# A change to a kernel

A Trainium2 kernel in raw Bass. Each change is traced through the code before it is run; then its result is given, and at the end why.

## The inputs

From the reference program:

~~~python
kernel_name = 'mk_macaron_d1_jaxref_r8_edc369'
_drawn_inputs = setup_inputs
def setup_inputs(seed: int=0):
    np.random.seed(seed)
    _w = jnp.asarray
    def _L0_attn_setup():
        import jax, jax.numpy as jnp
        import numpy as np
        D_MODEL = 128
        NUM_HEADS = 16
        B, S = (1, 512)
        key = jax.random.key(seed)
        kx, kq, kk, kv, ko = jax.random.split(key, 5)
        std = (1.0 / D_MODEL) ** 0.5
        def trunc(k):
            return std * jax.random.truncated_normal(k, -3.0, 3.0, (D_MODEL, D_MODEL), dtype=jnp.float32)
        return {'x': jax.random.normal(kx, (B, S, D_MODEL), dtype=jnp.float32), 'W_Q': trunc(kq), 'W_K': trunc(kk), 'W_V': trunc(kv), 'W_O': trunc(ko)}
    _L0_attn_in = _L0_attn_setup()
    def _L0_ffn_setup():
        import jax, jax.numpy as jnp
        import numpy as np
        NUM_EXPERTS = 8
        TOP_K = 2
        def _swiglu(x, w1, w2, w3):
            return jax.nn.silu(x @ w1) * (x @ w3) @ w2
        key = jax.random.key(seed)
        ks = jax.random.split(key, 9)
        B, S, D, H, E = (1, 128, 128, 128, NUM_EXPERTS)
        std = 0.02
        return {'x': jax.random.normal(ks[0], (B, S, D), jnp.float32), 'router_w': jax.random.normal(ks[1], (D, E), jnp.float32) * std, 'expert_bias': jnp.zeros((E,), jnp.float32), 'w1': jax.random.normal(ks[2], (E, D, H), jnp.float32) * std, 'w2': jax.random.normal(ks[3], (E, H, D), jnp.float32) * std, 'w3': jax.random.normal(ks[4], (E, D, H), jnp.float32) * std, 'sw1': jax.random.normal(ks[5], (D, H), jnp.float32) * std, 'sw2': jax.random.normal(ks[6], (H, D), jnp.float32) * std, 'sw3': jax.random.normal(ks[7], (D, H), jnp.float32) * std}
    _L0_ffn_in = _L0_ffn_setup()
    _d = {'L0_attn_x': _L0_attn_in['x'], 'L0_attn_W_Q': _L0_attn_in['W_Q'], 'L0_attn_W_K': _L0_attn_in['W_K'], 'L0_attn_W_V': _L0_attn_in['W_V'], 'L0_attn_W_O': _L0_attn_in['W_O'], 'L0_ffn_router_w': _L0_ffn_in['router_w'], 'L0_ffn_expert_bias': _L0_ffn_in['expert_bias'], 'L0_ffn_w1': _L0_ffn_in['w1'], 'L0_ffn_w2': _L0_ffn_in['w2'], 'L0_ffn_w3': _L0_ffn_in['w3'], 'L0_ffn_sw1': _L0_ffn_in['sw1'], 'L0_ffn_sw2': _L0_ffn_in['sw2'], 'L0_ffn_sw3': _L0_ffn_in['sw3']}
    _x0 = _d['L0_attn_x']
    _d['L0_attn_x'] = jax.random.normal(jax.random.fold_in(jax.random.key(seed), 1), (32, 256, 128), dtype=_x0.dtype)
    del _x0
    return _d
def setup_inputs(seed=0):
    import zlib
    import numpy as np
    out = dict(_drawn_inputs(seed))
    spreads = {'L0_ffn_expert_bias': (0.0, 0.8)}
    factors = {'L0_ffn_router_w': 8.0,
     'L0_ffn_w1': 8.0,
     'L0_ffn_w2': 8.0,
     'L0_ffn_w3': 8.0,
     'L0_ffn_sw1': 8.0,
     'L0_ffn_sw2': 8.0,
     'L0_ffn_sw3': 8.0}
    for name, (base, spread) in spreads.items():
        noise = np.random.default_rng([zlib.crc32(name.encode()), seed]).standard_normal(out[name].shape)
        drawn = base * np.exp(spread * noise) if base else spread * noise
        out[name] = jnp.asarray(drawn.astype(out[name].dtype))
    for name, factor in factors.items():
        out[name] = (out[name] * factor).astype(out[name].dtype)
    return out
~~~

## The kernel

This version passes the check below. Parts that the changes do not touch are left out, as marked.

~~~python
from contextlib import ExitStack
import concourse.bass as bass
from concourse import mybir
ALU = mybir.AluOpType
ACT = mybir.ActivationFunctionType
AX = mybir.AxisListType
F32 = mybir.dt.float32
F16 = mybir.dt.float16
BF16 = mybir.dt.bfloat16
P = 128
SEQ = 256
TILES = 4
CHUNK = TILES * P
CHUNKS = 32 * SEQ // CHUNK
EXPERTS = 8
STEPS = EXPERTS + 1
LAG = 3
LN_EPS = 1e-5
HEADS = 16
HEAD = P // HEADS
GROUPS = 4
ROWS = P // GROUPS
MAX_ROW = 3 * HEAD
SCALE = float(HEAD) ** -0.5
UNITS = 4
FAR = 1e30
GATE_PARTS = (0, 2, 7, 12, 17, 20)
GATE_STEPS = GATE_PARTS[-1]
DMA = 16
def run_pairs(eng, chunk):
    chunk(0, 0)
    chunk(1, 1)
    with eng.Fori(1, CHUNKS // 2 - 1) as pair:
        chunk(pair * 2, 0)
        chunk(pair * 2 + 1, 1)
    chunk(CHUNKS - 2, 0)
    chunk(CHUNKS - 1, 1)
def is_first(c):
    return isinstance(c, int) and c == 0
def is_last(c):
    return isinstance(c, int) and c == CHUNKS - 1
def exists(c):
    return not isinstance(c, int) or 0 <= c < CHUNKS
def wait_count(eng, sem, value):
    if not isinstance(value, int) or value > 0:
        eng.wait_ge(sem, value)
LN_STEPS = 2 * TILES
def norm_stats(dve, nc, c, x, buf, step, scaled):
    base = c * LN_STEPS
    wait_count(dve, scaled, c)
    for t in range(TILES):
        nc.vector.bn_stats(buf["stats"][:, t, :], x[:, c * TILES + t, :]).then_inc(step, 1)
    dve.wait_ge(step, base + TILES)
    nc.vector.memset(buf["spare"][:, :], 0.0)
    for t in range(TILES):
        nc.vector.bn_aggr(buf["moments"][:, t, :], buf["stats"][:, t, :]).then_inc(step, 1)
def norm_root(pool, nc, c, buf, step, rooted):
    pool.wait_ge(step, (c + 1) * LN_STEPS)
    nc.gpsimd.tensor_tensor(buf["var_eps"][:, :], buf["moments"][:, :, 1], buf["eps"][:, :], ALU.add).then_inc(rooted, 1)
    pool.wait_ge(rooted, 2 * c + 1)
    nc.gpsimd.tensor_tensor(buf["rstd"][:, :], buf["var_eps"][:, :], buf["power"][:, :], ALU.pow).then_inc(rooted, 1)
def norm_scale(dve, nc, c, x, buf, rooted, scaled):
    dve.wait_ge(rooted, 2 * c + 2)
    for t in range(TILES):
        last = nc.vector.tensor_scalar(buf["xn"][:, t, :], x[:, c * TILES + t, :], buf["moments"][:, t, 0:1],
                                       buf["rstd"][:, t:t + 1], ALU.subtract, ALU.mult)
    last.then_inc(scaled, 1)
def ffn_phase(nc, x, consts, w, phase, x_dram, out):
    with ExitStack() as ctx:
        def sb(name, shape, dt):
            return ctx.enter_context(nc.sbuf_tensor(f"{name}_{phase}", shape, dt))
        def bank(name):
            return ctx.enter_context(nc.psum_tensor(f"{name}_{phase}", [P, CHUNK], F32))
        def sem(name):
            return ctx.enter_context(nc.semaphore(f"{name}_{phase}"))
# ... lines 76 to 129 left out
            def norm(c, slot):
                if x_dram is not None:
                    dve.wait_ge(x_loaded[slot], ((c - slot) // 2 + 1) * DMA if isinstance(c, int)
                                else (c - slot) * (DMA // 2) + DMA)
                norm_stats(dve, nc, c, x, buf, ln_step, ln_done)
            def scale(c):
                wait_count(dve, xt_done, c)
                norm_scale(dve, nc, c, x, buf, ln_rooted, ln_done)
            def split_x(c, slot):
                dve.wait_ge(xhi_done, c + 1)
                nc.vector.tensor_tensor(xt_lo[slot][:, :], t_bank[:, :], xt_hi[slot][:, :],
                                        ALU.subtract).then_inc(xlo_done, 1)
# ... lines 142 to 146 left out
                def then(ins):
                    done[0] += 1
                    ins.then_inc(gate_step, 1)
                    if done[0] < last:
                        dve.wait_ge(gate_step, c * GATE_STEPS + done[0])
                def wide(v):
                    return v[:, :].unsqueeze(2).to_broadcast([P, TILES, EXPERTS])
# ... lines 154 to 210 left out
            def residual(c):
                dve.wait_ge(y_tok_done, c + 1)
                nc.vector.tensor_tensor(x[:, bass.ds(c * TILES, TILES), :], x[:, bass.ds(c * TILES, TILES), :],
                                        t_bank[:, :].rearrange("p (t d) -> p t d", d=P), ALU.add).then_inc(x_added, 1)
# ... lines 215 to 237 left out
        def _(pe):
            def turn_x(c):
                pe.wait_ge(ln_done, c + 1)
                wait_count(pe, x_added, c - 2)
                for t in range(TILES):
                    last = nc.tensor.transpose(t_bank[:, t * P:(t + 1) * P], xn[:, t, :], ident[:, :])
                last.then_inc(xt_done, 1)
            def router(c, slot):
                pe.wait_ge(xhi_done, c + 1)
                pe.wait_ge(xlo_done, c + 1)
                wait_count(pe, gate_t_done, c)
                for t in range(TILES):
                    tile = slice(t * P, (t + 1) * P)
                    pairs = ((xt_hi, w["router_hi"]), (xt_hi, w["router_lo"]), (xt_lo, w["router_hi"]))
                    for i, (xs, ws) in enumerate(pairs):
                        last = nc.tensor.matmul(logits[:, t, :], xs[slot][:, tile], ws[:, :],
                                                start=(i == 0), stop=(i == 2))
                last.then_inc(logits_done, 1)
            def turn_gates(c):
                pe.wait_ge(gates_done, c + 1)
                for t in range(TILES):
                    last = nc.tensor.transpose(gate_tp[:, t * P:(t + 1) * P], gate_parts[:, t, :],
                                               consts["ident16"][:, :])
                last.then_inc(gate_tp_done, 1)
            def up(c, slot, e):
                n, k = c * STEPS + e, (slot + e) % 2
                if e == 0:
                    pe.wait_ge(xhi_done, c + 1)
                    pe.wait_ge(xlo_done, c + 1)
                for dst, name, free, done in ((a_bank, "w1", silu_done, a_done), (b_bank, "w3", prod_done, b_done)):
                    wait_count(pe, free, n - 1)
                    pairs = ((w[name + "_hi"], xt_hi), (w[name + "_lo"], xt_hi), (w[name + "_hi"], xt_lo))
                    for i, (ws, xs) in enumerate(pairs):
                        last = nc.tensor.matmul(dst[k][:, :], ws[:, e, :], xs[slot][:, :], start=(i == 0), stop=(i == 2))
                    last.then_inc(done, 1)
            def spread_gate(c, slot, e):
                if e == 1:
                    pe.wait_ge(gate_t_done, c + 1)
                wait_count(pe, h_done, c * EXPERTS + e - 1)
                nc.tensor.matmul(gate_bank[:, :], select_gate[:, e - 1, :], gate_t[slot][:, :],
                                 start=True, stop=True).then_inc(gate_b_done, 1)
            def down(c, slot, e):
                n, k = c * STEPS + e, e % 3
                pe.wait_ge(hhi_done, n + 1)
                pe.wait_ge(hlo_done, n + 1)
                if e == 0:
                    wait_count(pe, yt_done, c)
                pairs = ((w["w2_hi"], h_hi), (w["w2_lo"], h_hi), (w["w2_hi"], h_lo))
                for i, (ws, hs) in enumerate(pairs):
                    last = nc.tensor.matmul(y_bank[:, :], ws[:, e, :], hs[k][:, :],
                                            start=(e == 0 and i == 0), stop=(e == STEPS - 1 and i == 2))
                last.then_inc(w2_done, 1)
            def turn_y(c):
                pe.wait_ge(yt_done, c + 1)
                pe.wait_ge(xlo_done, min(c + 2, CHUNKS) if isinstance(c, int) else c + 2)
                for t in range(TILES):
                    last = nc.tensor.transpose(t_bank[:, t * P:(t + 1) * P], yt[:, t * P:(t + 1) * P], ident[:, :])
                last.then_inc(y_tok_done, 1)
            def chunk(c, slot):
                for e in range(STEPS):
                    up(c, slot, e)
                    if e > 0:
                        spread_gate(c, slot, e)
                    if e == 0 and not is_last(c):
                        turn_x(c + 1)
                    if e >= LAG:
                        down(c, slot, e - LAG)
                    elif not is_first(c):
                        down(c - 1, 1 - slot, STEPS - LAG + e)
                    if e == 1 and not is_last(c):
                        router(c + 1, 1 - slot)
                    if e == 4 and not is_first(c):
                        turn_y(c - 1)
                    if e == 7 and not is_last(c):
                        turn_gates(c + 1)
            turn_x(0)
# ... lines 314 to 320 left out
        def _(act):
            def split_x(c, slot):
                act.wait_ge(xt_done, c + 1)
                wait_count(act, b_done, (c - 1) * STEPS)
                nc.scalar.activation(xt_hi[slot][:, :], t_bank[:, :], ACT.Copy).then_inc(xhi_done, 1)
            def expd(c):
                act.wait_ge(gate_step, c * GATE_STEPS + GATE_PARTS[1])
                nc.scalar.activation(g["expd"][:, :, :], g["shifted"][:, :, :], ACT.Exp).then_inc(expd_done, 1)
            def take_gates(c, slot):
                act.wait_ge(gate_tp_done, c + 1)
                wait_count(act, gate_b_done, (c - 1) * EXPERTS)
                nc.scalar.activation(gate_t[slot][:, :], gate_tp, ACT.Copy).then_inc(gate_t_done, 1)
            def silu_a(c, slot, e):
                n, k = c * STEPS + e, (slot + e) % 2
                act.wait_ge(a_done, n + 1)
                wait_count(act, prod_done, n - 1)
                nc.scalar.activation(silu[k][:, :], a_bank[k][:, :], ACT.Silu).then_inc(silu_done, 1)
            def split_h(c, slot, e):
                n, k = c * STEPS + e, e % 3
                if e == 0:
                    act.wait_ge(prod_done, n + 1)
                else:
                    act.wait_ge(h_done, c * EXPERTS + e)
                wait_count(act, w2_done, n - 2)
                wait_count(act, hlo_done, n - 2)
                nc.scalar.activation(h_hi[k][:, :], h[k][:, :], ACT.Copy).then_inc(hhi_done, 1)
            def take_y(c):
                act.wait_ge(w2_done, (c + 1) * STEPS)
                wait_count(act, y_tok_done, c)
                nc.scalar.activation(yt[:, :], y_bank[:, :], ACT.Copy, scale=0.5).then_inc(yt_done, 1)
            def chunk(c, slot):
                for e in range(STEPS):
                    silu_a(c, slot, e)
                    if e == 0 and not is_last(c):
                        split_x(c + 1, 1 - slot)
                    if e > 0:
                        split_h(c, slot, e - 1)
                    elif not is_first(c):
                        split_h(c - 1, 1 - slot, STEPS - 1)
                    if e == 3 and not is_first(c):
                        take_y(c - 1)
                    if e == 3 and not is_last(c):
                        expd(c + 1)
                    if e == 8 and not is_last(c):
                        take_gates(c + 1, 1 - slot)
            split_x(0, 0)
# ... lines 367 to 372 left out
        def _(pool):
            def low_part(c, e):
                n, k = c * STEPS + e, e % 3
                pool.wait_ge(hhi_done, n + 1)
                wait_count(pool, w2_done, n - 2)
                nc.gpsimd.tensor_tensor(h_lo[k][:, :], h[k][:, :], h_hi[k][:, :], ALU.subtract).then_inc(hlo_done, 1)
            def chunk(c, slot):
                for e in range(STEPS):
                    low_part(c, e)
                    if e == 5 and exists(c + 2):
                        norm_root(pool, nc, c + 2, buf, ln_step, ln_rooted)
            norm_root(pool, nc, 0, buf, ln_step, ln_rooted)
            norm_root(pool, nc, 1, buf, ln_step, ln_rooted)
            run_pairs(pool, chunk)
def split_weights(nc, consts, w, ffn, attn, bias, router):
    with ExitStack() as ctx:
        def sb(name, shape, dt):
            return ctx.enter_context(nc.sbuf_tensor(name, shape, dt))
        def sem(name):
            return ctx.enter_context(nc.semaphore(name))
# ... lines 393 to 395 left out
        turned_bank = ctx.enter_context(nc.psum_tensor("turned_bank", [P, 4 * P], F32))
# ... lines 397 to 403 left out
        def _(sp):
            for n in names:
                shared, routed = ffn[n]
                sp.dma_start(raw[n][:, 0, :], shared).then_inc(loaded, DMA)
                sp.dma_start(raw[n][:, 1:STEPS, :], routed.rearrange("e d h -> d e h")).then_inc(loaded, DMA)
            sp.dma_start(raw_router[:, :], router).then_inc(loaded, DMA)
            sp.dma_start(consts["bias"][:, :], bias.rearrange("(a e) -> a e", a=1).to_broadcast([P, EXPERTS])
                         ).then_inc(loaded, DMA)
            for n in attn:
                sp.dma_start(raw_attn[n][:, :], attn[n]).then_inc(loaded, DMA)
            sp.wait_ge(loaded, loads * DMA)
        @block.gpsimd
        def _(pool):
            nc.gpsimd.memset(zeros[:, :], 0.0).then_inc(zeroed, 1)
            pool.wait_ge(zeroed, 1)
            nc.gpsimd.affine_select(out=consts["ident"][:, :], in_=zeros[:, :], compare_op=ALU.not_equal, fill=1.0,
                                    base=0, pattern=[[-1, P]], channel_multiplier=1).then_inc(ident_done, 1)
            nc.gpsimd.affine_select(out=consts["causal"][:, :], in_=zeros[:, :], compare_op=ALU.is_ge, fill=-FAR,
                                    base=0, pattern=[[-1, P]], channel_multiplier=1).then_inc(tables, 1)
            nc.gpsimd.memset(consts["eps"][:, :], LN_EPS).then_inc(tables, 1)
            nc.gpsimd.memset(consts["power"][:, :], -0.5).then_inc(tables, 1)
            for e in range(EXPERTS):
                nc.gpsimd.memset(consts["order"][:, e:e + 1], float(EXPERTS - e)).then_inc(tables, 1)
        @block.tensor
        def _(pe):
            pe.wait_ge(loaded, loads * DMA)
            pe.wait_ge(ident_done, 1)
            for i, n in enumerate(attn):
                last = nc.tensor.transpose(turned_bank[:, i * P:(i + 1) * P], raw_attn[n][:, :], consts["ident"][:, :])
            last.then_inc(turned, 1)
        @block.scalar
        def _(act):
            act.wait_ge(loaded, loads * DMA)
            for n in names:
                nc.scalar.activation(w[n + "_hi"][:, :, :], raw[n][:, :, :], ACT.Copy).then_inc(hi_done, 1)
            nc.scalar.activation(w["router_hi"][:, :], raw_router[:, :], ACT.Copy).then_inc(hi_done, 1)
            act.wait_ge(turned, 1)
            nc.scalar.activation(w["attn_hi"][:, :, :], turned_bank[:, :].rearrange("p (i n) -> p i n", n=P),
                                 ACT.Copy).then_inc(hi_done, 1)
        @block.vector
        def _(dve):
            dve.wait_ge(ident_done, 1)
            ident = consts["ident"]
            nc.vector.tensor_copy(consts["ident16"][:, :], ident[:, :]).then_inc(tables, 1)
            nc.vector.tensor_copy(consts["ident_b"][:, :], ident[:, :]).then_inc(tables, 1)
            K = 2 * EXPERTS
# ... lines 450 to 461 left out
            nc.vector.tensor_tensor(w["attn_lo"][:, :, :], turned_bank[:, :].rearrange("p (i n) -> p i n", n=P),
                                    w["attn_hi"][:, :, :], ALU.subtract).then_inc(lo_done, 1)
            select_heads(nc, consts, tables)
def select_heads(nc, consts, tables):
    ident = consts["ident"][:, :].rearrange("p (g j d) -> p g j d", g=GROUPS, j=UNITS)
    for name, places in (("sel_q_hi", (0, 1)), ("sel_q_lo", (2,)), ("sel_k_hi", (0, 2)), ("sel_k_lo", (1,))):
        table = consts[name][:, :, :].rearrange("p g (j r) -> p g j r", r=ROWS)
        for place in range(ROWS // HEAD):
            dst = table[:, :, :, place * HEAD:(place + 1) * HEAD]
            if place in places:
                nc.vector.tensor_copy(dst, ident).then_inc(tables, 1)
            else:
                nc.vector.tensor_scalar(dst, ident, 0.0, None, ALU.mult).then_inc(tables, 1)
    nc.vector.tensor_reduce(consts["max_row"][:, :], consts["ident"][:, MAX_ROW:P:ROWS], AX.X,
                            ALU.add).then_inc(tables, 1)
JOBS = ["q", "k", "o10", "o11", "Q00", "K00", "y1", "Q01", "K01", "z1", "m10", "m11",
        "Q10", "K10", "o00", "o01", "Q11", "K11", "y0", "v", "z0", "x", "m00", "m01"]
SHIFT = {n: -2 if n == "x" else -1 if n in ("m00", "m01") or n[0] in "qkQKv" else 1 if n in ("o10", "o11", "y1", "z1")
         else 0 for n in JOBS}
def jobs_of(turn):
    return [n for n in JOBS if exists(turn - SHIFT[n])]
def job_at(c, name):
    if isinstance(c, int):
        turn = c + SHIFT[name]
        n = sum(len(jobs_of(t)) for t in range(-2, turn)) + jobs_of(turn).index(name)
        return n % 2, n // 2
    n = sum(len(jobs_of(t)) for t in range(-2, 1)) + (SHIFT[name] - 1) * len(JOBS) + JOBS.index(name)
    return n % 2, c * (len(JOBS) // 2) + n // 2
JOBS_BEHIND = ((("q", "k"), ("o10", "o11", "Q00", "K00"), ("y1", "Q01", "K01"), ("z1",)),
               (("Q10", "K10"), ("o00", "o01", "Q11", "K11"), ("y0", "v"), ("z0", "x")))
def attention_phase(nc, x, consts, w):
    with ExitStack() as ctx:
        def sb(name, shape, dt):
            return ctx.enter_context(nc.sbuf_tensor(f"{name}_at", shape, dt))
        def bank(name):
            return ctx.enter_context(nc.psum_tensor(f"{name}_at", [P, CHUNK], F32))
        def sem(name):
            return ctx.enter_context(nc.semaphore(f"{name}_at"))
        ident, ident16 = consts["ident"], consts["ident16"]
        buf = {
            "stats": sb("stats", [P, TILES, 6], F32), "moments": sb("moments", [P, TILES, 2], F32),
            "rstd": sb("rstd", [P, TILES], F32), "var_eps": sb("var_eps", [P, TILES], F32), "power": consts["power"],
            "eps": consts["eps"], "spare": sb("spare", [P, 1], F32),
            "xn": sb("xn", [P, TILES, P], F32),
        }
        xn = buf["xn"]
        xt_hi, xt_lo = sb("xt_hi", [P, CHUNK], F16), sb("xt_lo", [P, CHUNK], F16)
        part = {n: sb(n, [P, CHUNK], F16) for n in ("q_hi", "q_lo", "k_hi", "k_lo")}
        q_pack = [sb(f"q_pack{s}", [P, GROUPS, CHUNK], F16) for s in range(2)]
        k_pack = [sb(f"k_pack{s}", [P, GROUPS, CHUNK], F16) for s in range(2)]
        v_ones = [sb(f"v_ones{s}", [P, TILES, HEADS, ROWS], F32) for s in range(2)]
        neg_max = sb("neg_max", [P, 2, GROUPS, UNITS, ROWS], F16)
        probs = [sb(f"probs{s}", [P, 3, CHUNK], F32) for s in range(2)]
        o_t = [sb(f"o_t{s}", [P, UNITS, SEQ], F32) for s in range(2)]
        inv = sb("inv", [P, 2, UNITS, GROUPS], F32)
        y = sb("y", [P, 2, P], F32)
        yt_hi, yt_lo = sb("yt_hi", [P, SEQ], F16), sb("yt_lo", [P, SEQ], F16)
        score_bank = [bank(f"score{s}") for s in range(2)]
        prob_bank = [bank(f"prob{i}") for i in range(3)]
        o_bank = bank("o")
        job_bank = [bank(f"job{s}") for s in range(2)]
        job_written = [sem(f"job_written{s}") for s in range(2)]
        job_taken = [sem(f"job_taken{s}") for s in range(2)]
        ln_step, ln_rooted, ln_done, buffers_set = (sem(n) for n in ("ln_step", "ln_rooted", "ln_done", "buffers_set"))
        xhi_done, qkhi_done, yhi_done, inv_done = (sem(n) for n in ("xhi_done", "qkhi_done", "yhi_done", "inv_done"))
        mask_begun = sem("mask_begun")
        scored, max_done = sem("scored"), sem("max_done")
        st_done, exp_done, masked, pv_done, o_done = (
            sem(n) for n in ("st_done", "exp_done", "masked", "pv_done", "o_done"))
        block = ctx.enter_context(nc.Block())
        def take(eng, c, name):
            k, before = job_at(c, name)
            eng.wait_ge(job_written[k], before + 1)
            return job_bank[k], job_taken[k]
        def wait_taken(eng, c, name):
            k, before = job_at(c, name)
            eng.wait_ge(job_taken[k], before + 1)
        def packed(pack, name):
            b, half = int(name[1]), int(name[2])
            return pack[:, 2 * half:2 * half + 2, b * SEQ:(b + 1) * SEQ]
        def unit_rows(j):
            return slice(ROWS * j, ROWS * (j + 1))
        def turn_jobs(do, c, slot, names):
            for name in names:
                if exists(c - SHIFT[name]):
                    do(c - SHIFT[name], (slot - SHIFT[name]) % 2, name)
        @block.tensor
        def _(pe):
            def begin(c, name):
                k, before = job_at(c, name)
                wait_count(pe, job_taken[k], before)
                return job_bank[k], job_written[k]
            def product(dst, pairs):
                for n, (stationary, moving) in enumerate(pairs):
                    last = nc.tensor.matmul(dst, stationary, moving, start=(n == 0), stop=(n == 2))
                return last
            w_hi, w_lo = w["attn_hi"], w["attn_lo"]
            def job(c, slot, name):
                kind = name[0]
                if kind == "x":
                    pe.wait_ge(ln_done, c + 1)
                    dst, done = begin(c, name)
                    for t in range(TILES):
                        last = nc.tensor.transpose(dst[:, t * P:(t + 1) * P], xn[:, t, :], ident[:, :])
                elif kind in "qk":
                    wait_taken(pe, c, "x")
                    dst, done = begin(c, name)
                    i = "qk".index(kind)
                    last = product(dst[:, :], ((w_hi[:, i, :], xt_hi[:, :]), (w_lo[:, i, :], xt_hi[:, :]),
                                               (w_hi[:, i, :], xt_lo[:, :])))
                elif kind in "QK":
                    m, b, half = kind.lower(), int(name[1]), int(name[2])
                    wait_taken(pe, c, m)
                    dst, done = begin(c, name)
                    tokens = slice(b * SEQ, (b + 1) * SEQ)
                    for i in range(2):
                        tile = dst[:, i * SEQ:(i + 1) * SEQ]
                        nc.tensor.matmul(tile, consts[f"sel_{m}_hi"][:, 2 * half + i, :], part[m + "_hi"][:, tokens],
                                         start=True, stop=False)
                        last = nc.tensor.matmul(tile, consts[f"sel_{m}_lo"][:, 2 * half + i, :],
                                                part[m + "_lo"][:, tokens], start=False, stop=True)
                elif kind == "v":
                    dst, done = begin(c, name)
                    for t in range(TILES):
                        tile = slice(t * P, (t + 1) * P)
                        last = product(dst[:, tile], ((xt_hi[:, tile], w_hi[:, 2, :]), (xt_hi[:, tile], w_lo[:, 2, :]),
                                                      (xt_lo[:, tile], w_hi[:, 2, :])))
                elif kind == "o":
                    b, t = int(name[1]), int(name[2])
                    pe.wait_ge(o_done, c * 2 * UNITS + (b + 1) * UNITS)
                    dst, done = begin(c, name)
                    for j in range(UNITS):
                        last = nc.tensor.transpose(dst[:, j * P:(j + 1) * P], o_t[b][:, j, t * P:(t + 1) * P],
                                                   ident[:, :])
                elif kind == "y":
                    b = int(name[1])
                    wait_taken(pe, c, f"o{b}0")
                    wait_taken(pe, c, f"o{b}1")
                    dst, done = begin(c, name)
                    for t in range(2):
                        last = nc.tensor.transpose(dst[:, t * P:(t + 1) * P], y[:, t, :], ident[:, :])
                elif kind == "z":
                    wait_taken(pe, c, "y" + name[1])
                    dst, done = begin(c, name)
                    for t in range(2):
                        tile = slice(t * P, (t + 1) * P)
                        last = product(dst[:, tile], ((yt_hi[:, tile], w_hi[:, 3, :]), (yt_hi[:, tile], w_lo[:, 3, :]),
                                                      (yt_lo[:, tile], w_hi[:, 3, :])))
                elif kind == "m":
                    b, t = int(name[1]), int(name[2])
                    pe.wait_ge(max_done, c * 24 + (b + 1) * 12)
                    dst, done = begin(c, name)
                    for g in range(GROUPS):
                        last = nc.tensor.matmul(dst[:, g * P:(g + 1) * P],
                                                neg_max[:, t, g, :, :].rearrange("p j r -> p (j r)"), ident16[:, :],
                                                start=True, stop=True)
                last.then_inc(done, 1)
            def scores(c, slot, b, j):
                if j == 0:
                    wait_taken(pe, c, f"Q{b}1")
                    wait_taken(pe, c, f"K{b}1")
                rows, first = unit_rows(j), b * SEQ
                for i in range(3):
                    n = c * 24 + b * 12 + 3 * j + i
                    wait_count(pe, max_done, n - 1)
                    dst = score_bank[(3 * j + i) % 2]
                    groups = range(GROUPS) if i == 0 else range(2 * i - 2, 2 * i)
                    keys = P if i == 0 else SEQ
                    view = dst[:, :].rearrange("p (h k) -> p h k", k=keys)
                    nc.tensor.matmul(view[:, :, keys - P:keys], consts["ident_b"][:, :],
                                     consts["causal"][:, :].unsqueeze(1).to_broadcast([P, len(groups), P]),
                                     start=True, stop=False, skip_group_check=True)
                    q0 = first + (0 if i == 0 else P)
                    for h, g in enumerate(groups):
                        last = nc.tensor.matmul(view[:, h, :], q_pack[slot][rows, g, q0:q0 + P],
                                                k_pack[slot][rows, g, first:first + keys], start=False,
                                                stop=(h == len(groups) - 1), skip_group_check=True)
                    last.then_inc(scored, 1)
            def scores_t(c, slot, b, j):
                rows, first = unit_rows(j), b * SEQ
                unit = c * 2 * UNITS + b * UNITS + j
                if j == 0:
                    wait_taken(pe, c, f"m{b}0")
                    wait_taken(pe, c, f"m{b}1")
                for i in range(3):
                    wait_count(pe, exp_done, unit * 3 - 2 + i)
                    pe.wait_ge(buffers_set, 1)
                    keys = slice(first, first + P) if i < 2 else slice(first + P, first + SEQ)
                    queries = slice(keys.start, first + SEQ)
                    width = queries.stop - queries.start
                    for h, g in enumerate(range(2 * i, 2 * i + 2) if i < 2 else range(GROUPS)):
                        last = nc.tensor.matmul(prob_bank[i][:, h * width:(h + 1) * width],
                                                k_pack[slot][rows, g, keys], q_pack[slot][rows, g, queries],
                                                start=True, stop=True)
                    last.then_inc(st_done, 1)
            def weigh(c, slot, b, j):
                unit = c * 2 * UNITS + b * UNITS + j
                if j == 0 and b == 0:
                    wait_taken(pe, c, "v")
                pe.wait_ge(masked, unit * 2 + 2)
                wait_count(pe, o_done, unit)
                for t in range(2):
                    for g in range(GROUPS):
                        src = (probs[j % 2][:, g // 2, (g % 2) * SEQ:(g % 2 + 1) * SEQ] if t == 0
                               else probs[j % 2][:, 2, g * P:(g + 1) * P])
                        last = nc.tensor.matmul(o_bank[g * ROWS:(g + 1) * ROWS, t * P:SEQ],
                                                v_ones[slot][:, 2 * b + t, GROUPS * g + j, :], src,
                                                start=(t == 0), stop=(t == 1), skip_group_check=True)
                last.then_inc(pv_done, 1)
            def turn(c, slot):
                for b in range(2):
                    for j in range(UNITS):
                        scores_t(c, slot, b, j)
                        if b == 0:
                            scores(c, slot, 1, j)
                        elif exists(c + 1):
                            scores(c + 1, 1 - slot, 0, j)
                        if j > 0:
                            weigh(c, slot, b, j - 1)
                        elif b == 1:
                            weigh(c, slot, 0, UNITS - 1)
                        elif exists(c - 1):
                            weigh(c - 1, 1 - slot, 1, UNITS - 1)
                        turn_jobs(job, c, slot, JOBS_BEHIND[b][j])
                    turn_jobs(job, c, slot, ("m10", "m11") if b == 0 else ("m00", "m01"))
            turn_jobs(job, -2, 0, ("x",))
            turn_jobs(job, -1, 1, JOBS[:-3])
            turn_jobs(job, -1, 1, ("x",))
            for j in range(UNITS):
                scores(0, 0, 0, j)
            turn_jobs(job, -1, 1, ("m00", "m01"))
            run_pairs(pe, turn)
            weigh(CHUNKS - 1, 1, 1, UNITS - 1)
            turn_jobs(job, CHUNKS, 0, JOBS)
        @block.vector
        def _(dve):
            def norm(c):
                norm_stats(dve, nc, c, x, buf, ln_step, ln_done)
            def scale(c):
                if not is_first(c):
                    wait_taken(dve, c - 1, "x")
                norm_scale(dve, nc, c, x, buf, ln_rooted, ln_done)
            def job(c, slot, name):
                kind = name[0]
                if kind in "Kv":
                    return
                src, done = take(dve, c, name)
                if kind == "x":
                    dve.wait_ge(xhi_done, c + 1)
                    last = nc.vector.tensor_tensor(xt_lo[:, :], src[:, :], xt_hi[:, :], ALU.subtract)
                elif kind in "qk":
                    dve.wait_ge(qkhi_done, c * 2 + (1 if kind == "q" else 2))
                    last = nc.vector.tensor_tensor(part[kind + "_lo"][:, :], src[:, :], part[kind + "_hi"][:, :],
                                                   ALU.subtract)
                elif kind == "Q":
                    wait_count(dve, st_done, (c - 1) * 6 * UNITS)
                    last = nc.vector.tensor_copy(packed(q_pack[slot], name),
                                                 src[:, :].rearrange("p (g n) -> p g n", n=SEQ))
                elif kind == "m":
                    first = int(name[1]) * SEQ + int(name[2]) * P
                    q = q_pack[slot][:, :, first:first + P]
                    last = nc.vector.tensor_tensor(q, src[:, :].rearrange("p (g q) -> p g q", q=P), q, ALU.add)
                elif kind == "o":
                    b, t = int(name[1]), int(name[2])
                    o = src[:, :].rearrange("p (j g r) -> p j g r", j=UNITS, r=ROWS)
                    nc.vector.reciprocal(inv[:, t, :, :], o[:, :, :, HEAD]).then_inc(inv_done, 1)
                    dve.wait_ge(inv_done, c * 4 + 2 * b + t + 1)
                    last = nc.vector.tensor_tensor(y[:, t, :].rearrange("p (g j d) -> p j g d", j=UNITS, d=HEAD),
                                                   o[:, :, :, 0:HEAD],
                                                   inv[:, t, :, :].unsqueeze(3).to_broadcast([P, UNITS, GROUPS, HEAD]),
                                                   ALU.mult)
                elif kind == "y":
                    dve.wait_ge(yhi_done, c * 2 + int(name[1]) + 1)
                    last = nc.vector.tensor_tensor(yt_lo[:, :], src[:, 0:SEQ], yt_hi[:, :], ALU.subtract)
                elif kind == "z":
                    rows = x[:, bass.ds(c * TILES + 2 * int(name[1]), 2), :]
                    last = nc.vector.tensor_tensor(rows, rows, src[:, 0:SEQ].rearrange("p (t d) -> p t d", d=P),
                                                   ALU.add)
                last.then_inc(done, 1)
            def maxima(c, b, j):
                for i in range(3):
                    n = c * 24 + b * 12 + 3 * j + i
                    dve.wait_ge(scored, n + 1)
                    src = score_bank[(3 * j + i) % 2][:, :].rearrange("p (h k) -> p h k", k=P if i == 0 else SEQ)
                    dst = (neg_max[:, 0, :, j, MAX_ROW] if i == 0 else neg_max[:, 1, 2 * i - 2:2 * i, j, MAX_ROW])
                    nc.vector.tensor_reduce(dst, src, AX.X, ALU.max, negate=True).then_inc(max_done, 1)
            def turn(c, slot):
                for b in range(2):
                    for j in range(UNITS):
                        if b == 0:
                            maxima(c, 1, j)
                        elif exists(c + 1):
                            maxima(c + 1, 0, j)
                        if b == 1 and j == 1 and exists(c + 2):
                            norm(c + 2)
                        if b == 1 and j == 2 and exists(c + 2):
                            scale(c + 2)
                        turn_jobs(job, c, slot, JOBS_BEHIND[b][j])
                    turn_jobs(job, c, slot, ("m10", "m11") if b == 0 else ("m00", "m01"))
            nc.vector.memset(neg_max[:, :, :, :, :].rearrange("p a b c d -> p (a b c d)"), 0.0)
            for s in range(2):
                v = v_ones[s][:, :, :, :].rearrange("p t h r -> p (t h) r")
                nc.vector.memset(v[:, :, HEAD + 1:ROWS], 0.0)
                last = nc.vector.memset(v[:, :, HEAD:HEAD + 1], 1.0)
            last.then_inc(buffers_set, 1)
            norm(0)
            scale(0)
            turn_jobs(job, -2, 0, ("x",))
            turn_jobs(job, -1, 1, JOBS[:-3])
            norm(1)
            scale(1)
            turn_jobs(job, -1, 1, ("x",))
            dve.wait_ge(buffers_set, 1)
            for j in range(UNITS):
                maxima(0, 0, j)
            turn_jobs(job, -1, 1, ("m00", "m01"))
            run_pairs(dve, turn)
            turn_jobs(job, CHUNKS, 0, JOBS)
        @block.scalar
        def _(act):
            def job(c, slot, name):
                kind = name[0]
                if kind in "Qmoz":
                    return
                if kind == "y":
                    b = int(name[1])
                    if b == 1:
                        wait_taken(act, c, "z0")
                    elif not is_first(c):
                        wait_taken(act, c - 1, "z1")
                src, done = take(act, c, name)
                if kind == "x":
                    nc.scalar.activation(xt_hi[:, :], src[:, :], ACT.Copy).then_inc(xhi_done, 1)
                elif kind in "qk":
                    nc.scalar.activation(part[kind + "_hi"][:, :], src[:, :], ACT.Copy).then_inc(qkhi_done, 1)
                elif kind == "K":
                    nc.scalar.activation(packed(k_pack[slot], name), src[:, :].rearrange("p (g n) -> p g n", n=SEQ),
                                         ACT.Identity, bias=consts["max_row"][:, :]).then_inc(done, 1)
                elif kind == "v":
                    nc.scalar.activation(v_ones[slot][:, :, :, 0:HEAD],
                                         src[:, :].rearrange("p (t h d) -> p t h d", t=TILES, d=HEAD),
                                         ACT.Copy).then_inc(done, 1)
                elif kind == "y":
                    nc.scalar.activation(yt_hi[:, :], src[:, 0:SEQ], ACT.Copy).then_inc(yhi_done, 1)
            def exponents(c, b, j):
                unit = c * 2 * UNITS + b * UNITS + j
                for i in range(3):
                    act.wait_ge(st_done, unit * 3 + i + 1)
                    if i == 0:
                        wait_count(act, pv_done, unit - 1)
                    nc.scalar.activation(probs[j % 2][:, i, :], prob_bank[i][:, :], ACT.Exp,
                                         scale=SCALE).then_inc(exp_done, 1)
            def take_o(c, b, j):
                unit = c * 2 * UNITS + b * UNITS + j
                act.wait_ge(pv_done, unit + 1)
                nc.scalar.activation(o_t[b][:, j, :], o_bank[:, 0:SEQ], ACT.Copy).then_inc(o_done, 1)
            def turn(c, slot):
                for b in range(2):
                    for j in range(UNITS):
                        exponents(c, b, j)
                        if j > 0:
                            take_o(c, b, j - 1)
                        elif b == 1:
                            take_o(c, 0, UNITS - 1)
                        elif exists(c - 1):
                            take_o(c - 1, 1, UNITS - 1)
                        turn_jobs(job, c, slot, JOBS_BEHIND[b][j])
            act.wait_ge(buffers_set, 1)
            turn_jobs(job, -2, 0, ("x",))
            turn_jobs(job, -1, 1, JOBS[:-3])
            turn_jobs(job, -1, 1, ("x",))
            run_pairs(act, turn)
            take_o(CHUNKS - 1, 1, UNITS - 1)
            turn_jobs(job, CHUNKS, 0, JOBS)
        @block.gpsimd
        def _(pool):
            def mask(c, b, j):
                unit = c * 2 * UNITS + b * UNITS + j
                for i in range(2):
                    pool.wait_ge(exp_done, unit * 3 + 2 + i)
                    pool.sem_inc(mask_begun, 1)
                    p = (probs[j % 2][:, 0:2, :].rearrange("p i (h q) -> p (i h) q", q=SEQ)[:, :, 0:P] if i == 0
                         else probs[j % 2][:, 2, :].rearrange("p (h q) -> p h q", q=P))
                    nc.gpsimd.affine_select(out=p, in_=p, compare_op=ALU.is_ge, fill=0.0, base=0,
                                            pattern=[[0, GROUPS], [1, P]], channel_multiplier=-1).then_inc(masked, 1)
            def turn(c, slot):
                for b in range(2):
                    for j in range(UNITS):
                        mask(c, b, j)
                        if b == 1 and j == 1 and exists(c + 2):
                            norm_root(pool, nc, c + 2, buf, ln_step, ln_rooted)
            norm_root(pool, nc, 0, buf, ln_step, ln_rooted)
            norm_root(pool, nc, 1, buf, ln_step, ln_rooted)
            run_pairs(pool, turn)
def macaron_kernel(nc, L0_attn_x, L0_attn_W_Q, L0_attn_W_K, L0_attn_W_V, L0_attn_W_O, L0_ffn_router_w,
                   L0_ffn_expert_bias, L0_ffn_w1, L0_ffn_w2, L0_ffn_w3, L0_ffn_sw1, L0_ffn_sw2, L0_ffn_sw3, out):
    with ExitStack() as ctx:
        def sb(name, shape, dt):
            return ctx.enter_context(nc.sbuf_tensor(name, shape, dt))
        x = sb("x", [P, CHUNKS * TILES, P], F32)
        consts = {
            "ident": sb("ident", [P, P], F32), "ident16": sb("ident16", [P, P], F16),
            "ident_b": sb("ident_b", [P, P], BF16), "causal": sb("causal", [P, P], BF16),
            "bias": sb("bias", [P, EXPERTS], F32), "order": sb("order", [P, EXPERTS], F32),
            "power": sb("power", [P, TILES], F32), "eps": sb("eps", [P, TILES], F32),
            "max_row": sb("max_row", [P, 1], F32),
            "select_gate": sb("select_gate", [2 * EXPERTS, EXPERTS, P], F16),
        }
        for n in ("sel_q_hi", "sel_q_lo", "sel_k_hi", "sel_k_lo"):
            consts[n] = sb(n, [P, GROUPS, P], F16)
        w = {f"{n}_{part}": sb(f"{n}_{part}", [P, STEPS, P], F16)
             for n in ("w1", "w3", "w2") for part in ("hi", "lo")}
        for part in ("hi", "lo"):
            w["router_" + part] = sb("router_" + part, [P, EXPERTS], F16)
            w["attn_" + part] = sb("attn_" + part, [P, 4, P], F16)
        ffn = {"w1": (L0_ffn_sw1, L0_ffn_w1), "w3": (L0_ffn_sw3, L0_ffn_w3), "w2": (L0_ffn_sw2, L0_ffn_w2)}
        attn = {"wq": L0_attn_W_Q, "wk": L0_attn_W_K, "wv": L0_attn_W_V, "wo": L0_attn_W_O}
        x_dram = L0_attn_x.rearrange("b s d -> (b s) d")
        out_dram = out.rearrange("b s d -> (b s) d")
        split_weights(nc, consts, w, ffn, attn, L0_ffn_expert_bias, L0_ffn_router_w)
        ffn_phase(nc, x, consts, w, 0, x_dram, None)
        attention_phase(nc, x, consts, w)
        ffn_phase(nc, x, consts, w, 1, None, out_dram)
_INS = ['L0_attn_x', 'L0_attn_W_Q', 'L0_attn_W_K', 'L0_attn_W_V', 'L0_attn_W_O', 'L0_ffn_router_w',
        'L0_ffn_expert_bias', 'L0_ffn_w1', 'L0_ffn_w2', 'L0_ffn_w3', 'L0_ffn_sw1', 'L0_ffn_sw2', 'L0_ffn_sw3']
_OUTS = [((32, 256, 128), 'float32')]
def kernel(**inputs):
# ... lines 889 to 894 left out
    for name in _INS:
        a = _np.ascontiguousarray(inputs[name])
        arrays[f"in_{name}_dram"] = a
        args.append(nc.dram_tensor(f"in_{name}_dram", a.shape, _mybir.dt.from_np(a.dtype), kind="ExternalInput").ap())
    for i, (shape, dtype) in enumerate(_OUTS):
        dt = _mybir.dt.from_np(_np.dtype(dtype))
        args.append(nc.dram_tensor(f"out_{i}_dram", shape, dt, kind="ExternalOutput").ap())
    macaron_kernel(nc, *args)
    r = _run(nc, [arrays], core_ids=[0])
    got = tuple(r.results[0][f"out_{i}_dram"] for i in range(len(_OUTS)))
    return got[0]
~~~

## The check

Each version is built for the chip and then run in the instruction-level simulator with its race detector on. The run must end, and the outputs must be finite and agree with the reference within bounds. A version can fail by a data race, a semaphore race, a deadlock, NaN or inf, wrong values, a read of memory that it has not written, or a refusal by the build. The simulator fills memory that was never written with NaN and refuses most reads of bytes that still belong to an earlier tile.

## Change 1, to the kernel above

~~~diff
--- before.py
+++ after.py
@@ -474,8 +474,8 @@
                 nc.vector.tensor_scalar(dst, ident, 0.0, None, ALU.mult).then_inc(tables, 1)
     nc.vector.tensor_reduce(consts["max_row"][:, :], consts["ident"][:, MAX_ROW:P:ROWS], AX.X,
                             ALU.add).then_inc(tables, 1)
-JOBS = ["q", "k", "o10", "o11", "Q00", "K00", "y1", "Q01", "K01", "z1", "m10", "m11",
-        "Q10", "K10", "o00", "o01", "Q11", "K11", "y0", "v", "z0", "x", "m00", "m01"]
+JOBS = ["q", "k", "o10", "o11", "Q00", "K00", "Q01", "K01", "y1", "m10", "m11", "z1",
+        "Q10", "K10", "o00", "o01", "Q11", "K11", "y0", "v", "m00", "m01", "z0", "x"]
 SHIFT = {n: -2 if n == "x" else -1 if n in ("m00", "m01") or n[0] in "qkQKv" else 1 if n in ("o10", "o11", "y1", "z1")
          else 0 for n in JOBS}
 def jobs_of(turn):
@@ -487,8 +487,8 @@
         return n % 2, n // 2
     n = sum(len(jobs_of(t)) for t in range(-2, 1)) + (SHIFT[name] - 1) * len(JOBS) + JOBS.index(name)
     return n % 2, c * (len(JOBS) // 2) + n // 2
-JOBS_BEHIND = ((("q", "k"), ("o10", "o11", "Q00", "K00"), ("y1", "Q01", "K01"), ("z1",)),
-               (("Q10", "K10"), ("o00", "o01", "Q11", "K11"), ("y0", "v"), ("z0", "x")))
+JOBS_BEHIND = ((("q", "k"), ("o10", "o11", "Q00", "K00"), ("Q01", "K01", "y1"), ("m10", "m11", "z1")),
+               (("Q10", "K10"), ("o00", "o01", "Q11", "K11"), ("y0", "v"), ("m00", "m01", "z0", "x")))
 def attention_phase(nc, x, consts, w):
     with ExitStack() as ctx:
         def sb(name, shape, dt):
@@ -510,7 +510,7 @@
         q_pack = [sb(f"q_pack{s}", [P, GROUPS, CHUNK], F16) for s in range(2)]
         k_pack = [sb(f"k_pack{s}", [P, GROUPS, CHUNK], F16) for s in range(2)]
         v_ones = [sb(f"v_ones{s}", [P, TILES, HEADS, ROWS], F32) for s in range(2)]
-        neg_max = sb("neg_max", [P, 2, GROUPS, UNITS, ROWS], F16)
+        neg_max = [sb(f"neg_max{b}", [P, 2, GROUPS, UNITS, ROWS], F16) for b in range(2)]
         probs = [sb(f"probs{s}", [P, 3, CHUNK], F32) for s in range(2)]
         o_t = [sb(f"o_t{s}", [P, UNITS, SEQ], F32) for s in range(2)]
         inv = sb("inv", [P, 2, UNITS, GROUPS], F32)
@@ -536,6 +536,10 @@
         def wait_taken(eng, c, name):
             k, before = job_at(c, name)
             eng.wait_ge(job_taken[k], before + 1)
+        def unit_ahead(c, slot, b, j):
+            at = b * UNITS + j + UNITS + 1
+            later, at = divmod(at, 2 * UNITS)
+            return (c + later, (slot + later) % 2, *divmod(at, UNITS)) if exists(c + later) else None
         def packed(pack, name):
             b, half = int(name[1]), int(name[2])
             return pack[:, 2 * half:2 * half + 2, b * SEQ:(b + 1) * SEQ]
@@ -613,15 +617,15 @@
                     dst, done = begin(c, name)
                     for g in range(GROUPS):
                         last = nc.tensor.matmul(dst[:, g * P:(g + 1) * P],
-                                                neg_max[:, t, g, :, :].rearrange("p j r -> p (j r)"), ident16[:, :],
+                                                neg_max[b][:, t, g, :, :].rearrange("p j r -> p (j r)"), ident16[:, :],
                                                 start=True, stop=True)
                 last.then_inc(done, 1)
-            def scores(c, slot, b, j):
-                if j == 0:
+            def scores(c, slot, b, j, parts=(0, 1, 2)):
+                if j == 0 and parts[0] == 0:
                     wait_taken(pe, c, f"Q{b}1")
                     wait_taken(pe, c, f"K{b}1")
                 rows, first = unit_rows(j), b * SEQ
-                for i in range(3):
+                for i in parts:
                     n = c * 24 + b * 12 + 3 * j + i
                     wait_count(pe, max_done, n - 1)
                     dst = score_bank[(3 * j + i) % 2]
@@ -672,24 +676,26 @@
                 for b in range(2):
                     for j in range(UNITS):
                         scores_t(c, slot, b, j)
-                        if b == 0:
-                            scores(c, slot, 1, j)
-                        elif exists(c + 1):
-                            scores(c + 1, 1 - slot, 0, j)
+                        if j == UNITS - 1:
+                            turn_jobs(job, c, slot, JOBS_BEHIND[b][j][:2])
+                        ahead = unit_ahead(c, slot, b, j)
+                        if ahead:
+                            scores(*ahead, parts=(0, 1))
                         if j > 0:
                             weigh(c, slot, b, j - 1)
                         elif b == 1:
                             weigh(c, slot, 0, UNITS - 1)
                         elif exists(c - 1):
                             weigh(c - 1, 1 - slot, 1, UNITS - 1)
-                        turn_jobs(job, c, slot, JOBS_BEHIND[b][j])
-                    turn_jobs(job, c, slot, ("m10", "m11") if b == 0 else ("m00", "m01"))
+                        if ahead:
+                            scores(*ahead, parts=(2,))
+                        turn_jobs(job, c, slot, JOBS_BEHIND[b][j][2 if j == UNITS - 1 else 0:])
             turn_jobs(job, -2, 0, ("x",))
-            turn_jobs(job, -1, 1, JOBS[:-3])
-            turn_jobs(job, -1, 1, ("x",))
+            turn_jobs(job, -1, 1, JOBS[:-4])
             for j in range(UNITS):
                 scores(0, 0, 0, j)
-            turn_jobs(job, -1, 1, ("m00", "m01"))
+            turn_jobs(job, -1, 1, JOBS[-4:])
+            scores(0, 0, 1, 0)
             run_pairs(pe, turn)
             weigh(CHUNKS - 1, 1, 1, UNITS - 1)
             turn_jobs(job, CHUNKS, 0, JOBS)
@@ -743,23 +749,23 @@
                     n = c * 24 + b * 12 + 3 * j + i
                     dve.wait_ge(scored, n + 1)
                     src = score_bank[(3 * j + i) % 2][:, :].rearrange("p (h k) -> p h k", k=P if i == 0 else SEQ)
-                    dst = (neg_max[:, 0, :, j, MAX_ROW] if i == 0 else neg_max[:, 1, 2 * i - 2:2 * i, j, MAX_ROW])
+                    dst = (neg_max[b][:, 0, :, j, MAX_ROW] if i == 0 else neg_max[b][:, 1, 2 * i - 2:2 * i, j, MAX_ROW])
                     nc.vector.tensor_reduce(dst, src, AX.X, ALU.max, negate=True).then_inc(max_done, 1)
             def turn(c, slot):
                 for b in range(2):
                     for j in range(UNITS):
-                        if b == 0:
-                            maxima(c, 1, j)
-                        elif exists(c + 1):
-                            maxima(c + 1, 0, j)
+                        if j == UNITS - 1:
+                            turn_jobs(job, c, slot, JOBS_BEHIND[b][j][:2])
+                        ahead = unit_ahead(c, slot, b, j)
+                        if ahead:
+                            maxima(ahead[0], *ahead[2:])
                         if b == 1 and j == 1 and exists(c + 2):
                             norm(c + 2)
                         if b == 1 and j == 2 and exists(c + 2):
                             scale(c + 2)
-                        turn_jobs(job, c, slot, JOBS_BEHIND[b][j])
-                    turn_jobs(job, c, slot, ("m10", "m11") if b == 0 else ("m00", "m01"))
-            nc.vector.memset(neg_max[:, :, :, :, :].rearrange("p a b c d -> p (a b c d)"), 0.0)
+                        turn_jobs(job, c, slot, JOBS_BEHIND[b][j][2 if j == UNITS - 1 else 0:])
             for s in range(2):
+                nc.vector.memset(neg_max[s][:, :, :, :, :].rearrange("p a b c d -> p (a b c d)"), 0.0)
                 v = v_ones[s][:, :, :, :].rearrange("p t h r -> p (t h) r")
                 nc.vector.memset(v[:, :, HEAD + 1:ROWS], 0.0)
                 last = nc.vector.memset(v[:, :, HEAD:HEAD + 1], 1.0)
@@ -767,14 +773,14 @@
             norm(0)
             scale(0)
             turn_jobs(job, -2, 0, ("x",))
-            turn_jobs(job, -1, 1, JOBS[:-3])
+            turn_jobs(job, -1, 1, JOBS[:-4])
             norm(1)
             scale(1)
-            turn_jobs(job, -1, 1, ("x",))
             dve.wait_ge(buffers_set, 1)
             for j in range(UNITS):
                 maxima(0, 0, j)
-            turn_jobs(job, -1, 1, ("m00", "m01"))
+            turn_jobs(job, -1, 1, JOBS[-4:])
+            maxima(0, 1, 0)
             run_pairs(dve, turn)
             turn_jobs(job, CHUNKS, 0, JOBS)
         @block.scalar
@@ -828,8 +834,7 @@
                         turn_jobs(job, c, slot, JOBS_BEHIND[b][j])
             act.wait_ge(buffers_set, 1)
             turn_jobs(job, -2, 0, ("x",))
-            turn_jobs(job, -1, 1, JOBS[:-3])
-            turn_jobs(job, -1, 1, ("x",))
+            turn_jobs(job, -1, 1, JOBS)
             run_pairs(act, turn)
             take_o(CHUNKS - 1, 1, UNITS - 1)
             turn_jobs(job, CHUNKS, 0, JOBS)
~~~

### Trace

1. Hunks in order.
- `JOBS`/`JOBS_BEHIND`: new order (y1 after Q01/K01, m10/m11 before z1, m00/m01 before z0/x). This remaps `job_bank` parity and the `job_written`/`job_taken` counts.
- `neg_max`: one F16 tile becomes two, indexed by `b`.
- `unit_ahead`: new index helper.
- PE job "m" reads `neg_max[b]`; `scores` gets `parts`.
- PE `turn` and prelude: m jobs at j=3 go first, then score parts 0,1, `weigh`, part 2, remaining jobs.
- DVE `maxima`, `turn`, memsets and prelude follow the same pattern.
- ACT prelude becomes one `JOBS` call.

2. Does each engine still walk `JOBS` in order? Concatenating `JOBS_BEHIND` gives q k | o10 o11 Q00 K00 | Q01 K01 y1 | m10 m11 z1 | Q10 K10 | o00 o01 Q11 K11 | y0 v | m00 m01 z0 x, which equals `JOBS`. At j=3, PE and DVE split it with `[:2]` and `[2:]`, keeping the order. ACT skips m and z. In the prelude, `JOBS[:-4]` then `JOBS[-4:]` (m00 m01 z0 x) is the whole list, and z0 is filtered because chunk -1 does not exist.

3. Does symbolic `job_at` agree with the integer form? `jobs_of(-2)` has 1 entry, `jobs_of(-1)` 14, `jobs_of(0)` 20, so 35 jobs precede turn 1. The loop covers c=2..13 (CHUNKS is 16), and turn 13 still has all 24 jobs. For x of chunk 3 the integer form gives 35+23=58; the symbolic form gives 3·24+(35-72+23)=58. Waits inside the loop at c=2 (m00, v of chunk 2; z0 of chunk 1; x of chunk 3) refer to turn 1 or later, where the formula is exact.

4. `unit_ahead` by hand: (0,0)→(c,1,1); (0,1)→(c,1,2); (0,2)→(c,1,3); (0,3)→(c+1,0,0); (1,0)→(c+1,0,1); (1,2)→(c+1,0,3); (1,3)→(c+1,1,0). The prelude covers (0,0,0..3) and `scores(0, 0, 1, 0)`, so turn 0 starts at n=15. At c=15 everything from (0,3) on returns None on both engines. No unit is skipped or repeated. The tuple unpacks as c, slot, b, j in `scores`, and `maxima(ahead[0], *ahead[2:])` drops the slot.

5. Score banks: `(3 * j + i) % 2` equals n%2, since 12 and 24 are even. `wait_count(pe, max_done, n - 1)` means maximum n-2, the previous user of that bank, is finished. Splitting off part 2 leaves the order 0,1,2, so `scored` is still counted correctly.

6. Are packed operands ready for the earlier scores? `scores(c+1,..,0,0)` at (0,3) waits for Q01 and K01 of c+1, both served at (0,2) in the new order. `scores(c+1,..,1,0)` at (1,3) waits for Q11/K11, served at (1,1). Q00 and Q01 have indices 4 and 6, the same bank, so the later count covers the earlier; likewise K00/K01. With `parts=(2,)` and j=0 the wait is skipped, but parts 0,1 of that unit already made it on PE.

7. Is `neg_max` overwritten before m reads it? m10 at (0,3) waits `max_done` c·24+24, reached by unit (c,1,3) at (0,2). Unit (c,1,0) was written in the previous turn at (1,3), while m00 of c was being handled; with a single tile, the (j=0) rows would have mixed both batches. With two tiles, m00 reads `neg_max[0]` and that write goes to `neg_max[1]`. DVE takes m10/m11 of c, waiting `job_written` from the matmuls that read `neg_max[1]`, at (0,3), before it writes `neg_max[1]` again at (1,3). `neg_max[0]` is read by m00/m01 at (1,3), taken by DVE there, and next written at the following (0,3). Both directions close.

8. First contents: both tiles are memset in the `for s` loop ahead of the last v_ones memset, which increments `buffers_set`. VectorE is strict FIFO by the Trainium skill's TensorE page, but that page does not make a same-engine read safe. The retained `dve.wait_ge(buffers_set, 1)` before `maxima` supplies the wait, and PE reads only after `max_done`. Rows other than MAX_ROW are therefore zero rather than NaN.

9. Could the m add in `q_pack` collide with score reads? m10 changes batch 1 of `q_pack[slot]` after all of (c,1,*) was scored; PE is meanwhile reading batch 0 in `scores_t(c,0,3)` and `q_pack[1-slot]` in the ahead scores. m00 changes batch 0 of `q_pack[1-slot]` while the ahead unit reads batch 1. `scores_t` at j=0 waits for m{b}0 and m{b}1, so shifted queries are complete. Q writes to a slot two chunks old still wait `st_done` (c-1)·24, and the raw scores of that older chunk came before those `scores_t`.

10. Deadlock at (0,3)? PE: `scores_t(3)`, m10 (index 9, needs index 7 K01 taken by ACT at (0,2)), m11 (index 10, needs y1 taken by DVE at (0,2) with `yhi_done` from ACT). DVE maxima for (c,1,3) need part 2, issued after `weigh(c,0,1)`, whose masks and `take_o(c,0,0)` depend only on exponents already fed. DVE then takes m10, m11 and meets the ahead maxima. PE parts 0,1 need `max_done` c·24+23 and +24, already met. Part 2 needs only part 0's maximum, and `weigh(c,0,2)` between them depends on ACT and pool, not DVE. z1 needs m10 taken and y1 taken, both behind DVE. No cycle.

11. (1,3): m00 (20) needs y0 (18), m01 (21) needs v (19), both served at (1,2); z0 needs m00, x needs m01. x also needs `ln_done`, from `scale` at (1,2), with its pool root at (1,1). ACT's x follows exponents(1,3) and `take_o(1,2)`, whose `weigh` comes before z0 and x on PE. `yt` reuse: y1 waits z0, which precedes it by most of a turn; y0 waits z1 from (0,3), before (1,2). Both keep their guards.

12. Prelude: x of chunk 1 now comes after m00/m01. DVE runs `scale(1)` first, then maxima, so PE's `ln_done` 2 is met. Overwriting `xt_hi` follows v of chunk 0 on PE through x's `job_written`; the PSUM page says matmuls complete in program order. DVE's x uses `xhi_done` 2, and ACT issues it with nothing left ahead. The final turn 16 leaves only o10 o11 y1 z1 of chunk 15, filtered identically everywhere.

13. Space: the additional tile is 2·4·4·32·2 = 2 KiB, and the PSUM banks remain 2+3+1+2 = 8. Operands keep their shapes and dtypes, so no new instruction rule applies.

14. Weighing: the riskiest access is the write of unit (c+1,1,0)'s maxima while batch 0's m jobs are in flight. `neg_max[b]` together with DVE's `take` of m10/m11 closes it. The reordered banks match on all three engines, and no circular wait appears. The forecast is a pass.

Verdict before the run: it passes the check (chance of passing: 92 in 100).

### Result

The version passed the check.

## Why change 1 passed

A near version deadlocked:

~~~text
DeadlockException: Deadlock detected!
simulate(): machine quiescent with 23 timeline(s) still parked — deadlock:
  core 0 I-3588: parked on SemWait { wait: SyncWait { sync_type: semaphore, id: 148, ant_name: Some("max_done_at"), wait_mode: sem_ge_imm, wait_value: Some(25), wait_reg: None }, receive_overhead_ns: 29 }
  core 0 I-6590: parked on SemWait { wait: SyncWait { sync_type: semaphore, id: 135, ant_name: Some("job_written1_at"), wait_mode: sem_ge_imm, wait_value: Some(11), wait_reg: None }, receive_overhead_ns: 7 }
[cut]
~~~

From that version to this one:

~~~diff
--- before.py
+++ after.py
@@ -677,4 +677,6 @@
                     for j in range(UNITS):
                         scores_t(c, slot, b, j)
+                        if j == UNITS - 1:
+                            turn_jobs(job, c, slot, JOBS_BEHIND[b][j][:2])
                         ahead = unit_ahead(c, slot, b, j)
                         if ahead:
@@ -688,5 +690,5 @@
                         if ahead:
                             scores(*ahead, parts=(2,))
-                        turn_jobs(job, c, slot, JOBS_BEHIND[b][j])
+                        turn_jobs(job, c, slot, JOBS_BEHIND[b][j][2 if j == UNITS - 1 else 0:])
             turn_jobs(job, -2, 0, ("x",))
             turn_jobs(job, -1, 1, JOBS[:-4])
~~~

At (0,3) both engines must meet in one order. DVE serves `turn_jobs(job, c, slot, JOBS_BEHIND[b][j][:2])`, that is m10 and m11, before the ahead `maxima`. PE may hold only two unreduced score banks, because `wait_count(pe, max_done, n - 1)` stops each part until the bank's previous user is reduced.

The same `[:2]` call under `if j == UNITS - 1:` on PE keeps the order right. It issues the m jobs first, and they need only maxima already requested. DVE can then take them and go on to the maxima that part 2 awaits.

The near version lacked that call on PE and issued every job after `scores(*ahead, parts=(2,))`. Its two printed waits fit turn 0 exactly. Part 2 of unit (1,0,0) has n = 26 and waits for `max_done_at` 25, the maximum of n = 24. m10 of chunk 0 is job 1+14+6 = 21, so it is on bank 1 with 10 before it, and DVE waits for `job_written1_at` 11. DVE would produce the first only after the second, and PE the second only after the first. The message does not name the engines, but in the code only PE's `scores` waits for `max_done` 25, and only DVE takes m10.

The deciding rule comes from the code's waits and each engine's program order.

On a chip. No chip run of this version is shown, and a pass in the simulator leaves that open.

The trace in hindsight. The forecast was right. Step 10 decided it: m10 and m11 are issued before part 2, so part 2's wait on part 0's maximum closes no cycle. The near run confirms that danger.

Step 7 is false in "with a single tile, the (j=0) rows would have mixed both batches": DVE takes m00 and m01 before the ahead maxima at (1,3) and in the prelude, and m10 and m11 before them at (0,3). Every read is finished before the write, even with one tile. Step 14 repeats it in "while batch 0's m jobs are in flight": they are already taken, and the riskiest place was the deadlock order.

Step 11 is false in "precedes it by most of a turn": z0 at (1,3) to y1 at (0,2) is three of eight units.

The pass settles the prelude order in the simulator.

To carry over. When jobs are moved around bank-limited producer work on one engine, compare the consumer engine's order at the same loop position, and check that no producer wait needs a reduction which the consumer issues only after a job the producer has yet to write.
